# Rescheduling of the first group's weight-slab quantization across Pool, ACT, DVE and SP, with a reordered Pool and ACT prologue

A Trainium2 kernel in raw Bass, reviewed for correctness before it was run.

## The reference

~~~python
import numpy as np
import jax
import jax.numpy as jnp
def _softmax(x, axis=-1):
    return jax.nn.softmax(x, axis=axis)
def _gelu(x):
    return jax.nn.gelu(x, approximate=True)
def _silu(x):
    return jax.nn.silu(x)
def _sigmoid(x):
    return jax.nn.sigmoid(x)
def _layernorm(x, axis=-1, eps=1e-05):
    m = jnp.mean(x, axis=axis, keepdims=True)
    v = jnp.var(x, axis=axis, keepdims=True)
    return (x - m) / jnp.sqrt(v + eps)
def _scatter_add(tgt, idx, src, axis=0):
    return tgt.at[idx].add(src)
def _segment_sum(src, seg, n):
    return jax.ops.segment_sum(src, seg, n)
kernel_name = 'mk_decoder_preln_d1_seqx_r4_25f238'
def setup_inputs(seed: int=0):
    np.random.seed(seed)
    _w = jnp.asarray
    def _rec_inputs():
        import jax
        import jax.numpy as jnp
        _rk = jax.random.key(seed)
        x = -0.000125 + 0.9999 * jax.random.normal(jax.random.fold_in(_rk, 1), (16, 128, 512), jnp.float32)
        _lenS = 128 - jax.random.randint(jax.random.fold_in(_rk, 7), (16,), 0, max(1, 128 // 4) + 1, jnp.int32)
        _lenS2 = 128 - jax.random.randint(jax.random.fold_in(_rk, 8), (16,), 0, max(1, 128 // 4) + 1, jnp.int32)
        _ctx_2048P = jax.random.normal(jax.random.fold_in(_rk, 11), (16, 16, 512), jnp.float32)
        _ctx_2048c = jax.random.dirichlet(jax.random.fold_in(_rk, 511), 0.3 * jnp.ones((16,), jnp.float32), (16, 128))
        _ctx_2048t = jnp.einsum('bsk,bkd->bsd', _ctx_2048c, _ctx_2048P)
        _ctx_2048t = _ctx_2048t * jax.lax.rsqrt(jnp.mean(jnp.square(_ctx_2048t)) + 1e-12) * 0.953939
        ctx_2048 = -0.000514642 + 1.00011 * (_ctx_2048t + 0.3 * jax.random.normal(jax.random.fold_in(_rk, 611), (16, 128, 512), jnp.float32))
        _validS = jnp.arange(128)[None, :] < _lenS[:, None]
        _validS2 = jnp.arange(128)[None, :] < _lenS2[:, None]
        _causal = jnp.tril(jnp.ones((128, 128), dtype=bool))
        mask_BxS2_bk0 = jnp.logical_not(jnp.broadcast_to(_validS2[:, :], (16, 128)))
        return (x, ctx_2048, mask_BxS2_bk0)
    x, ctx_2048, mask_BxS2_bk0 = _rec_inputs()
    def _L0_attn_setup():
        import jax, jax.numpy as jnp
        import numpy as np
        import math
        B, S, D, H = (4, 512, 512, 16)
        HD = D // H
        def _alibi_slopes(n_heads):
            return jnp.asarray([2.0 ** (-8.0 / n_heads * (h + 1)) for h in range(n_heads)], dtype=jnp.float32)
        key = jax.random.key(seed)
        ks = jax.random.split(key, 10)
        w = lambda k: jax.random.normal(k, (D, D), dtype=jnp.float32) * 0.02
        b = lambda k: jax.random.normal(k, (D,), dtype=jnp.float32) * 0.01
        return {'hidden_states': jax.random.normal(ks[0], (B, S, D), dtype=jnp.float32), 'Wq': w(ks[1]), 'bq': b(ks[2]), 'Wk': w(ks[3]), 'bk': b(ks[4]), 'Wv': w(ks[5]), 'bv': b(ks[6]), 'Wo': w(ks[7]), 'bo': b(ks[8]), 'alibi_slopes': _alibi_slopes(H)}
    _L0_attn_all = _L0_attn_setup()
    _L0_attn_in = {k: v for k, v in _L0_attn_all.items() if k in ('Wq', 'bq', 'Wk', 'bk', 'Wv', 'bv', 'Wo', 'bo', 'alibi_slopes')}
    del _L0_attn_all
    def _L0_xattn_setup():
        import jax, jax.numpy as jnp
        import numpy as np
        key = jax.random.key(seed)
        k1, k2, k3 = jax.random.split(key, 3)
        B, S, D, M = (8, 512, 512, 128)
        hidden_states = jax.random.normal(k1, (B, S, D), dtype=jnp.float32)
        memory_tokens = jax.random.normal(k2, (B, M, D), dtype=jnp.float32)
        memory_mask = jax.random.randint(k3, (B, M), 0, 2).astype(jnp.bool_)
        return {'hidden_states': hidden_states, 'memory_tokens': memory_tokens, 'memory_mask': memory_mask}
    _L0_xattn_all = _L0_xattn_setup()
    _L0_xattn_in = {k: v for k, v in _L0_xattn_all.items() if k in ()}
    del _L0_xattn_all
    def _L0_ffn_setup():
        import jax, jax.numpy as jnp
        import numpy as np
        B, S, H, I = (1, 64, 512, 1536)
        def _quantized_matmul(x, w, scale):
            wq = w.astype(jnp.float8_e4m3fn).astype(x.dtype)
            y = jnp.einsum('bsi,io->bso', x, wq)
            return y * scale
        key = jax.random.key(seed)
        ks = jax.random.split(key, 7)
        return {'x': jax.random.normal(ks[0], (B, S, H), dtype=jnp.float32), 'gate_w': jax.random.normal(ks[1], (H, I), dtype=jnp.float32) * 0.02, 'up_w': jax.random.normal(ks[2], (H, I), dtype=jnp.float32) * 0.02, 'down_w': jax.random.normal(ks[3], (I, H), dtype=jnp.float32) * 0.02, 'gate_scale': jax.random.uniform(ks[4], (I,), dtype=jnp.float32, minval=0.5, maxval=1.5), 'up_scale': jax.random.uniform(ks[5], (I,), dtype=jnp.float32, minval=0.5, maxval=1.5), 'down_scale': jax.random.uniform(ks[6], (H,), dtype=jnp.float32, minval=0.5, maxval=1.5)}
    _L0_ffn_all = _L0_ffn_setup()
    _L0_ffn_in = {k: v for k, v in _L0_ffn_all.items() if k in ('gate_w', 'up_w', 'down_w', 'gate_scale', 'up_scale', 'down_scale')}
    del _L0_ffn_all
    return {'x': x, 'ctx_2048': ctx_2048, 'mask_BxS2_bk0': mask_BxS2_bk0, 'L0_attn_Wq': _L0_attn_in['Wq'], 'L0_attn_bq': _L0_attn_in['bq'], 'L0_attn_Wk': _L0_attn_in['Wk'], 'L0_attn_bk': _L0_attn_in['bk'], 'L0_attn_Wv': _L0_attn_in['Wv'], 'L0_attn_bv': _L0_attn_in['bv'], 'L0_attn_Wo': _L0_attn_in['Wo'], 'L0_attn_bo': _L0_attn_in['bo'], 'L0_attn_alibi_slopes': _L0_attn_in['alibi_slopes'], 'L0_ffn_gate_w': _L0_ffn_in['gate_w'], 'L0_ffn_up_w': _L0_ffn_in['up_w'], 'L0_ffn_down_w': _L0_ffn_in['down_w'], 'L0_ffn_gate_scale': _L0_ffn_in['gate_scale'], 'L0_ffn_up_scale': _L0_ffn_in['up_scale'], 'L0_ffn_down_scale': _L0_ffn_in['down_scale']}
def reference(x, ctx_2048, mask_BxS2_bk0, L0_attn_Wq, L0_attn_bq, L0_attn_Wk, L0_attn_bk, L0_attn_Wv, L0_attn_bv, L0_attn_Wo, L0_attn_bo, L0_attn_alibi_slopes, L0_ffn_gate_w, L0_ffn_up_w, L0_ffn_down_w, L0_ffn_gate_scale, L0_ffn_up_scale, L0_ffn_down_scale):
    import jax
    import jax.numpy as jnp
    def _L0_attn_ref(hidden_states, Wq, bq, Wk, bk, Wv, bv, Wo, bo, alibi_slopes):
        import jax, jax.numpy as jnp
        import numpy as np
        import math
        B, S, D, H = (4, 512, 512, 16)
        HD = D // H
        def _alibi_slopes(n_heads):
            return jnp.asarray([2.0 ** (-8.0 / n_heads * (h + 1)) for h in range(n_heads)], dtype=jnp.float32)
        Bn, t, _ = hidden_states.shape
        split = lambda x: x.reshape(Bn, t, H, HD).transpose(0, 2, 1, 3)
        q = split(hidden_states @ Wq.T + bq)
        k = split(hidden_states @ Wk.T + bk)
        v = split(hidden_states @ Wv.T + bv)
        scores = jnp.einsum('bhsd,bhtd->bhst', q, k)
        pos = jnp.arange(t)
        rel = (pos[None, :] - pos[:, None]).astype(scores.dtype)
        bias = alibi_slopes[:, None, None] * rel
        scores = (scores + bias[None]) / math.sqrt(HD)
        scores = 30.0 * jnp.tanh(scores / 30.0)
        causal = pos[:, None] >= pos[None, :]
        scores = jnp.where(causal[None, None], scores, -jnp.inf)
        probs = jax.nn.softmax(scores, axis=-1)
        ctx = jnp.einsum('bhst,bhtd->bhsd', probs, v)
        ctx = ctx.transpose(0, 2, 1, 3).reshape(Bn, t, D)
        return ctx @ Wo.T + bo
    def _L0_xattn_ref(hidden_states, memory_tokens, memory_mask):
        import jax, jax.numpy as jnp
        import numpy as np
        B, S, D = hidden_states.shape
        scale = 1.0 / jnp.sqrt(jnp.asarray(D, hidden_states.dtype))
        scores = jnp.einsum('bsd,bmd->bsm', hidden_states, memory_tokens) * scale
        neg_inf = jnp.asarray(-1e+30, scores.dtype)
        scores = jnp.where(memory_mask[:, None, :], scores, neg_inf)
        attn = jax.nn.softmax(scores, axis=-1)
        readout = jnp.einsum('bsm,bmd->bsd', attn, memory_tokens)
        valid_b = jnp.any(memory_mask, axis=-1)
        out = jnp.where(valid_b[:, None, None], readout, jnp.zeros_like(readout))
        return out
    def _L0_ffn_ref(x, gate_w, up_w, down_w, gate_scale, up_scale, down_scale):
        import jax, jax.numpy as jnp
        import numpy as np
        B, S, H, I = (1, 64, 512, 1536)
        def _quantized_matmul(x, w, scale):
            wq = w.astype(jnp.float8_e4m3fn).astype(x.dtype)
            y = jnp.einsum('bsi,io->bso', x, wq)
            return y * scale
        gate = jax.nn.silu(_quantized_matmul(x, gate_w, gate_scale))
        up = _quantized_matmul(x, up_w, up_scale)
        fuse = gate * up
        return _quantized_matmul(fuse, down_w, down_scale)
    x = x + _L0_attn_ref(_layernorm(x, axis=-1), L0_attn_Wq, L0_attn_bq, L0_attn_Wk, L0_attn_bk, L0_attn_Wv, L0_attn_bv, L0_attn_Wo, L0_attn_bo, L0_attn_alibi_slopes)
    x = x + _L0_xattn_ref(_layernorm(x, axis=-1), ctx_2048, mask_BxS2_bk0)
    x = x + _L0_ffn_ref(_layernorm(x, axis=-1), L0_ffn_gate_w, L0_ffn_up_w, L0_ffn_down_w, L0_ffn_gate_scale, L0_ffn_up_scale, L0_ffn_down_scale)
    return x
_drawn_inputs = setup_inputs
def setup_inputs(seed=0):
    import zlib
    import numpy as np
    out = dict(_drawn_inputs(seed))
    spreads = {}
    factors = {'L0_attn_Wq': 7.435,
     'L0_attn_bq': 53.141,
     'L0_attn_Wk': 7.128,
     'L0_attn_bk': 64.0,
     'L0_attn_bv': 8.0,
     'L0_attn_bo': 6.472,
     'L0_attn_alibi_slopes': 4.259}
    for name, (base, spread) in spreads.items():
        noise = np.random.default_rng([zlib.crc32(name.encode()), seed]).standard_normal(out[name].shape)
        drawn = base * np.exp(spread * noise) if base else spread * noise
        out[name] = jnp.asarray(drawn.astype(out[name].dtype))
    for name, factor in factors.items():
        out[name] = (out[name] * factor).astype(out[name].dtype)
    return out
~~~

## The kernel before

This version passed the check below.

Parts that the change does not touch are left out, as marked.

~~~python
from contextlib import ExitStack
import concourse.bass as bass
from concourse import mybir
B, S, D, H, F = 16, 128, 512, 16, 1536
HD = D // H
P = 128
KT = D // P
GT = 4
G = B // GT
TG = GT * S
HG = H // 4
FT = F // P
EPS = 1e-5
CAP = 30.0
X_SCALE = float(D) ** -0.5
NEG = 1e30
UNBOUNDED = 3e38
EXPONENT_BITS = 0x7F800000
MIN_NORMAL = 2.0 ** -6
ROUNDER = 1.5 * 2.0 ** 20
OVERFLOWS = 2.0 ** 128 / 464.0
ALU = mybir.AluOpType
ACT = mybir.ActivationFunctionType
AX = mybir.AxisListType
F32 = mybir.dt.float32
F32R = mybir.dt.float32r
U32 = mybir.dt.uint32
I32 = mybir.dt.int32
U8 = mybir.dt.uint8
Q_BANK, K_BANK, S_BANK, C_BANK, E_BANK = 0, 1, 2, 6, 7
T2_BANK, RO_BANK, XS_BANK, PT_BANK = 2, 3, 4, 5
F_BANK = 7
Q_BUFS = 6
SLABS = 3 * FT
GU_SLABS = 2 * FT
PLACES = (4, 5, 10, 11, 0, 1, 6, 7, 2, 3, 8, 9)
DOWN_FIRST = 8
ROUNDED = ((2, 1, 2, 1),) + ((4, 3, 0, 2),) * (G - 1)
FLAGGED = ((0, 2, 1, 2),) + ((3, 4, 0, 2),) * (G - 1)
PREPARED = ((3, 1, 2, 1),) + ((4, 3, 0, 2),) * (G - 1)
FIRST, REST, ALL = slice(0, P), slice(P, D), slice(0, D)
W_PARTS = ((0, FIRST), (1, FIRST), (0, REST), (1, REST), (2, ALL), (3, ALL))
V_PART, WO_PART = 4, 5
def slabs_at(table, g, hg):
    first = sum(map(sum, table[:g])) + sum(table[g][:hg])
    return range(first, first + table[g][hg])
def slabs_after(table):
    return range(sum(map(sum, table)), SLABS)
def build(nc, x, memT, mem, mask, wT, small, bv, bo, gate_w, up_w, down_w, down_s, out):
    quantized = nc.dram_tensor("quantized", [SLABS, P, 512], F32).ap()
    with ExitStack() as ctx:
        def sb(name, shape, dt, where=ctx):
            return where.enter_context(nc.sbuf_tensor(name, shape, dt))
        def sem(name):
            return ctx.enter_context(nc.semaphore(name))
        bank = [ctx.enter_context(nc.psum_tensor(f"bank{n}", [P, 512], F32)) for n in range(8)]
        x_res = sb("x_res", [P, B, D], F32)
        xn2 = sb("xn2", [P, GT, D], F32)
        identity = sb("identity", [P, P], F32)
        bn = [sb(f"bn{n}", [P, GT, 6], F32) for n in range(2)]
        mv = [sb(f"mv{n}", [P, GT, 2], F32) for n in range(2)]
        var_eps = [sb(f"var_eps{n}", [P, GT], F32) for n in range(2)]
        rstd = [sb(f"rstd{n}", [P, GT], F32) for n in range(2)]
        minus_half = sb("minus_half", [P, GT], F32)
        shift = sb("shift", [P, GT], F32)
        small_c = sb("small_c", [P, 3 * HG + 2 * FT], F32)
        bq_c, bk_c, slope_p = (small_c[:, n * HG:(n + 1) * HG] for n in range(3))
        gate_c, up_c = (small_c[:, 3 * HG + n * FT:3 * HG + (n + 1) * FT] for n in range(2))
        half_gate = sb("half_gate", [P, FT], F32)
        fuse_c = sb("fuse_c", [P, FT], F32)
        ones = sb("ones", [P, P], F32)
        sums_to = sb("sums_to", [P, GT, HD], F32)
        rec = sb("rec", [P, S], F32)
        flags = sb("flags", [P, GU_SLABS], F32)
        flag = sb("flag", [P, 1], F32)
        valid = sb("valid", [P, GT], F32)
        x_bias = sb("x_bias", [P, 2], F32)
        x_den = sb("x_den", [P, 2], F32)
        x_rec = sb("x_rec", [P, 2], F32)
        x_w = sb("x_w", [P, 2], F32)
        part_i = sb("part_i", [P, 1], I32)
        bits_i = sb("bits_i", [P, 2], I32)
        odd = sb("odd", [P, 2], F32)
        even = sb("even", [P, 2], F32)
        minus_odd = sb("minus_odd", [P, 1], F32)
        slope_lo = sb("slope_lo", [P, HG], F32)
        slope_part = sb("slope_part", [P, HG], F32)
        in_left = sb("in_left", [P, HG], F32)
        in_right = sb("in_right", [P, HG], F32)
        slope_hi = sb("slope_hi", [P, HG], F32R)
        place_n = sb("place_n", [P, S], F32)
        R_WO, R_XT, R_CT, R_END = 12288, 16384, 20480, 24576
        reduced = sb("reduced", [P, R_END], F32R)
        w_hi = reduced[:, 0:6144].rearrange("p (m k n) -> p m k n", m=3, k=KT)
        w_lo = reduced[:, 6144:12288].rearrange("p (m k n) -> p m k n", m=3, k=KT)
        wo_hi = reduced[:, R_WO:R_WO + 2048].rearrange("p (k n) -> p k n", k=KT)
        wo_lo = reduced[:, R_WO + 2048:R_XT].rearrange("p (k n) -> p k n", k=KT)
# ... lines 98 to 142 left out
        consts_made, identity_made, sums_to_made = sem("consts_made"), sem("identity_made"), sem("sums_to_made")
        part_made, place_made, bits_made, bits_cast = sem("part_made"), sem("place_made"), sem("bits_made"), sem("bits_cast")
        slope_step, bias_made = sem("slope_step"), sem("bias_made")
        w_hi_made, w_lo_made = sem("w_hi_made"), sem("w_lo_made")
        fuse_c_made = sem("fuse_c_made")
# ... lines 148 to 183 left out
        def wait_rounded(e, n):
            if n < GU_SLABS:
                e.wait_ge(q_rounded, n + 1)
            else:
                e.wait_ge(q_flagged, n - GU_SLABS + 1)
        def stored(n):
# ... lines 190 to 194 left out
        def _(pe):
# ... lines 196 to 319 left out
            def gate_up(g, f, banks):
                if f == 0:
                    for i in range(GT):
                        wait_drained(pe, ("N", G, i) if g == 0 else ("T3", g, i))
                if g == 0:
                    pe.wait_ge(gu_loaded[f], 16)
# ... lines 326 to 333 left out
            def down(g, i, b):
                dst, done = take(("D", g, i), b)
                t = slice(i * S, (i + 1) * S)
                for f in range(FT):
                    if i == 0:
                        pe.wait_ge(f_lo_ready, g * FT + f + 1)
                    if g == 0 and i == 0 and f in (0, DOWN_FIRST):
                        pe.wait_ge(down_loaded if f == 0 else down_late_loaded, 16)
                    for n, part in enumerate((f_hi, f_lo)):
                        ins = pe.matmul(dst[:], part[:, f, t], down_q[:, f], start=(f + n == 0), stop=(f + n == FT))
# ... lines 344 to 408 left out
            for g in range(G):
# ... lines 410 to 412 left out
                if g < G - 1:
                    for i in range(GT):
                        turn_x3(g + 1, i, (2, 4, 0, 1)[i] if g == 0 else i)
                for i in range(GT):
                    down(g, i, (5, 6, 7, 2)[i] if g == 0 else 4 + i)
                    if g == i == 0:
                        cross(G - 1, 6)
        @block.sync
        def _(sp):
# ... lines 422 to 438 left out
            def load_slab(n):
# ... lines 440 to 445 left out
                if n < GU_SLABS:
                    src = (gate_w, up_w)[n % 2].rearrange("(k p) (f m) -> f p k m", p=P, m=P)[n // 2]
                    sp.dma_start(dst.rearrange("p (k m) -> p k m", k=KT), src).then_inc(q_loaded[n % Q_BUFS], 16)
                else:
                    src = down_w.rearrange("(f p) n -> f p n", p=P)[n - GU_SLABS]
                    sp.dma_start(dst, src).then_inc(q_loaded[n % Q_BUFS], 16)
# ... lines 452 to 454 left out
            def load_memT(g, i):
                if g:
                    wait_filled(sp, ("XS", g - 1, i))
                else:
                    sp.wait_ge(w_lo_made, WO_PART + 1)
                sp.dma_start(memT_sb[:, i], memT[g * GT + i].rearrange("(k p) m -> p k m", p=P)).then_inc(memT_loaded[i], 16)
# ... lines 461 to 479 left out
            for g in range(G):
                for hg in range(HG):
# ... lines 482 to 490 left out
                    if g == G - 1 and hg == 3:
                        wait_filled(sp, ("K", g, HG - 1))
                        for f in range(4, FT):
                            load_gate_up(f)
                    slab_steps(slabs_at(ROUNDED, g, hg))
            slab_steps(slabs_after(ROUNDED))
            for i in range(GT):
                load_memT(G - 1, i)
# ... lines 499 to 505 left out
            wait_filled(sp, ("XS", G - 1, GT - 1))
            sp.dma_start(down_c[:], down_s.partition_broadcast(P)).then_inc(down_c_loaded, 16)
            wait_filled(sp, ("U", 0, FT - 1))
            sp.dma_start(down_q[:, DOWN_FIRST:].bitcast(F32),
                         quantized[GU_SLABS + DOWN_FIRST:].rearrange("f p n -> p f n")).then_inc(down_late_loaded, 16)
            for t in range(B):
                sp.wait_ge(y_ready, t + 1)
                sp.dma_start(out[t], y_sb[:, t % 2, :]).then_inc(y_stored[t % 2], 16)
            sp.wait_ge(y_stored[0], 16 * B // 2)
            sp.wait_ge(y_stored[1], 16 * B // 2)
        @block.gpsimd
        def _(pool):
            pool.memset(identity[:], 0.0).then_inc(consts_made, 1)
            pool.memset(ones[:], 1.0).then_inc(consts_made, 1)
            pool.memset(minus_half[:], -0.5).then_inc(consts_made, 1)
            pool.memset(sums_to[:], 0.0).then_inc(consts_made, 1)
            pool.iota(part_i[:], pattern=[[0, 1]], base=0, channel_multiplier=1).then_inc(part_made, 1)
            pool.iota(place_n[:], pattern=[[1, S]], base=0, channel_multiplier=0,
                      allow_small_or_imprecise_dtypes=True).then_inc(place_made, 1)
            pool.wait_ge(consts_made, 4)
            pool.affine_select(out=identity[:], in_=identity[:], compare_op=ALU.not_equal, fill=1.0,
                               base=0, pattern=[[-1, P]], channel_multiplier=1).then_inc(identity_made, 1)
            for i in range(GT):
                pool.memset(sums_to[:, i, i * HD // GT:(i + 1) * HD // GT], 1.0).then_inc(sums_to_made, 1)
            def norm_scale(lane, n):
                scaled = n + (1 if lane else GT)
                pool.wait_ge(var_ready[lane], n * GT + GT)
                pool.tensor_scalar(var_eps[lane][:], mv[lane][:, :, 1], EPS, 1.0, ALU.add, ALU.mult)\
                    .then_inc(eps_added[lane], 1)
                pool.wait_ge(eps_added[lane], scaled)
                pool.tensor_tensor(rstd[lane][:], var_eps[lane][:], minus_half[:], ALU.pow).then_inc(rstd_ready[lane], 1)
            def low_part(g, hg):
                m = g * HG + hg
                pool.wait_ge(ctx_hi, m + 1)
                pool.tensor_tensor(cT_lo[:, hg, :], ctxT[:], cT_hi[:, hg, :].bitcast(F32), ALU.subtract)\
                    .then_inc(ctx_lo, 1)
            def causal(g, hg):
                for j in range(4):
                    pool.wait_ge(exped, (g * HG + hg) * 4 + j + 1)
                    pool.affine_select(out=probs[:, j], in_=probs[:, j], compare_op=ALU.is_ge, fill=0.0,
                                       base=0, pattern=[[0, GT], [1, S]], channel_multiplier=-1).then_inc(masked, 1)
            def round_slabs(slabs):
                for n in slabs:
                    w, m = q_w[:, n % Q_BUFS, :], q_m[:, n % 2, :]
                    pool.wait_ge(q_prepared, n + 1)
                    pool.tensor_tensor(w, w, m, ALU.add).then_inc(q_sum, 1)
                    pool.wait_ge(q_sum, n + 1)
                    pool.tensor_tensor(w, w, m, ALU.subtract).then_inc(q_rounded, 1)
            def flag_slabs(slabs):
                for n in slabs:
                    if n >= GU_SLABS:
                        w = q_w[:, n % Q_BUFS, :]
                        pool.wait_ge(q_flag, n + 1)
                        pool.tensor_tensor(w, w, q_j[:, n % 2, :], ALU.add).then_inc(q_flagged, 1)
            def add_bo(g, i):
                pool.wait_ge(xn_ready[0], (g + 1) * GT)
                pool.tensor_tensor(token_tile(g, i), token_tile(g, i), bo_b[:], ALU.add).then_inc(bo_added, 1)
            for i in range(GT):
                pool.wait_ge(eps_added[0], i + 1)
                pool.tensor_tensor(rstd[0][:, i:i + 1], var_eps[0][:, i:i + 1], minus_half[:, i:i + 1], ALU.pow)\
                    .then_inc(rstd_made, 1)
            pool.wait_ge(bits_cast, 1)
            pool.tensor_scalar(even[:], odd[:], -1.0, 1.0, ALU.mult, ALU.add).then_inc(slope_step, 1)
            pool.tensor_scalar(minus_odd[:], odd[:, 0:1], -1.0, 1.0, ALU.mult, ALU.mult).then_inc(slope_step, 1)
            pool.wait_ge(small_loaded, 16)
            pool.tensor_scalar(slope_hi[:], slope_p[:], 1.0, 1.0, ALU.mult, ALU.mult).then_inc(slope_step, 1)
            pool.wait_ge(slope_step, 3)
            pool.tensor_tensor(slope_lo[:], slope_p[:], slope_hi[:].bitcast(F32), ALU.subtract).then_inc(slope_step, 1)
            pool.tensor_scalar(slope_part[:], slope_hi[:].bitcast(F32), even[:, 1:2], 1.0, ALU.mult, ALU.mult)\
                .then_inc(slope_step, 1)
            pool.wait_ge(slope_step, 5)
            pool.tensor_scalar(slope_lo[:], slope_lo[:], odd[:, 1:2], 1.0, ALU.mult, ALU.mult).then_inc(slope_step, 1)
            pool.wait_ge(slope_step, 6)
            pool.tensor_tensor(slope_part[:], slope_part[:], slope_lo[:], ALU.add).then_inc(slope_step, 1)
            pool.wait_ge(slope_step, 7)
            pool.tensor_scalar(in_left[:], slope_part[:], odd[:, 0:1], 1.0, ALU.mult, ALU.mult).then_inc(slope_step, 1)
            pool.tensor_scalar(in_right[:], slope_part[:], even[:, 0:1], 1.0, ALU.mult, ALU.mult).then_inc(slope_step, 1)
            pool.wait_ge(slope_step, 9)
            pool.wait_ge(place_made, 1)
            for hg in range(HG):
                pool.tensor_scalar(bias_l[:, hg, :], place_n[:], even[:, 0:1], in_left[:, hg:hg + 1], ALU.mult, ALU.add)\
                    .then_inc(bias_made, 1)
                pool.tensor_scalar(bias_r[:, hg, :], place_n[:], minus_odd[:], in_right[:, hg:hg + 1], ALU.mult, ALU.add)\
                    .then_inc(bias_made, 1)
            pool.wait_ge(params_loaded, 16 * 3)
            for g in range(G):
                slabs = slabs_at(ROUNDED, g, 0)
                if g == 0:
                    for i in range(GT):
                        add_bo(g, i)
                else:
                    round_slabs(slabs[:1])
                causal(g, 0)
                if g:
                    low_part(g - 1, 3)
                    norm_scale(0, g + 1)
                    for i in range(2):
                        add_bo(g, i)
                    round_slabs(slabs[1:])
                else:
                    round_slabs(slabs)
                flag_slabs(slabs_at(FLAGGED, g, 0))
                slabs = slabs_at(ROUNDED, g, 1)
                if g:
                    round_slabs(slabs[:1])
                else:
                    norm_scale(0, g + 1)
                causal(g, 1)
                if g == 0:
                    low_part(g, 0)
                    round_slabs(slabs)
                else:
                    for i in range(2, GT):
                        add_bo(g, i)
                    round_slabs(slabs[1:])
                flag_slabs(slabs_at(FLAGGED, g, 1))
                if g:
                    low_part(g, 0)
                if g:
                    norm_scale(1, g - 1)
                slabs = slabs_at(ROUNDED, g, 2)
                round_slabs(slabs[:1])
                causal(g, 2)
                low_part(g, 1)
                round_slabs(slabs[1:])
                flag_slabs(slabs_at(FLAGGED, g, 2))
                slabs = slabs_at(ROUNDED, g, 3)
                round_slabs(slabs[:1])
                causal(g, 3)
                low_part(g, 2)
                round_slabs(slabs[1:])
                flag_slabs(slabs_at(FLAGGED, g, 3))
            def ffn_low(g, f):
                pool.wait_ge(f_hi_ready, g * FT + f + 1)
                pool.tensor_tensor(f_lo[:, f, :], fused[:, f % 2, :], f_hi[:, f, :].bitcast(F32),
                                   ALU.subtract).then_inc(f_lo_ready, 1)
            late, flagged = slabs_after(ROUNDED), slabs_after(FLAGGED)
            ffn_low(0, 0)
            flag_slabs(flagged[:1])
# ... lines 645 to 665 left out
        def _(act):
            def weight_high(n):
                m, cols = W_PARTS[n]
                act.wait_ge(raw_loaded[n], 16)
                dst = w_hi[:, m] if m < 3 else wo_hi
                act.activation(dst[:, :, cols], raw[m].rearrange("p (k n) -> p k n", k=KT)[:, :, cols],
                               ACT.Copy).then_inc(w_hi_made, 1)
            def x_high(g, i):
                src = wait_filled(act, ("N", g, i))
                act.activation(xT_hi[:, :, i * S:(i + 1) * S], src[:].rearrange("p (k s) -> p k s", k=KT),
                               ACT.Copy).then_inc(xT_hi_ready, 1)
            def k_out(g, hg):
                src = wait_filled(act, ("K", g, hg))
                act.activation(kT[:], src[:], ACT.Identity, bias=bk_c[:, hg:hg + 1]).then_inc(drain_sem(("K", g, hg)), 1)
            def q_out(g, hg):
                src = wait_filled(act, ("Q", g, hg))
                act.activation(qT[:], src[:], ACT.Identity, bias=bq_c[:, hg:hg + 1]).then_inc(drain_sem(("Q", g, hg)), 1)
            def tanh(g, hg, j):
                src = wait_filled(act, ("S", g, hg, j))
                act.activation(probs[:, j].rearrange("p i s -> p (i s)"), src[:], ACT.Tanh,
                               scale=1.0 / (float(HD) ** 0.5 * CAP)).then_inc(drain_sem(("S", g, hg, j)), 1)
            def exp(g, hg, j):
                wait_drained(act, ("S", g, hg, j))
                act.activation(probs[:, j], probs[:, j], ACT.Exp, scale=CAP).then_inc(exped, 1)
            def context_high(g, hg):
                if g and hg == 0:
                    wait_filled(act, ("WO", g - 1, GT - 1))
                wait_drained(act, ("C", g, hg))
                act.activation(cT_hi[:, hg, :], ctxT[:], ACT.Copy).then_inc(ctx_hi, 1)
            def flag_slabs(slabs):
                for n in slabs:
                    w, over = q_w[:, n % Q_BUFS, :], q_j[:, n % 2, :]
                    act.wait_ge(q_rounded, n + 1)
                    if n - 2 >= GU_SLABS:
                        act.wait_ge(q_flagged, n - 2 - GU_SLABS + 1)
                    act.activation(over, w, ACT.Copy, scale=OVERFLOWS).then_inc(q_over, 1)
                    act.wait_ge(q_over, n + 1)
                    act.activation(over, over, ACT.Copy, scale=0.0,
                                   accum_out=flags[:, n:n + 1] if n < GU_SLABS else None).then_inc(q_flag, 1)
            def cross(g, k):
                if 0 <= k - 2 < GT:
                    i = k - 2
                    src = wait_filled(act, ("PT", g, i))
                    act.activation(x_pT[:, i % 2, :], src[:, 0:S], ACT.Copy).then_inc(drain_sem(("PT", g, i)), 1)
                if 0 <= k - 1 < GT:
                    n = (k - 1) % 2
                    act.wait_ge(xs_ready, g * GT + k)
                    act.activation(x_sc[:, n, :], x_sc[:, n, :], ACT.Exp, bias=x_bias[:, n:n + 1],
                                   accum_out=x_den[:, n:n + 1]).then_inc(xs_exped, 1)
                if k < GT:
                    src = wait_filled(act, ("T2", g, k))
                    act.activation(x2T[:].rearrange("p k s -> p (k s)"), src[:], ACT.Copy)\
                        .then_inc(drain_sem(("T2", g, k)), 1)
            def norm_first(i):
                act.wait_ge(shift_made, i + 1)
                act.activation(xn1[:, i, :], token_tile(0, i), ACT.Identity, bias=shift[:, i:i + 1],
                               scale=rstd[0][:, i:i + 1]).then_inc(xn_ready[0], 1)
            norm_first(0)
            norm_first(1)
            x_high(0, 0)
            norm_first(2)
            x_high(0, 1)
            norm_first(3)
            weight_high(0)
            x_high(0, 2)
            x_high(0, 3)
            weight_high(1)
            weight_high(2)
            weight_high(3)
            act.wait_ge(small_loaded, 16)
            q_out(0, 0)
            weight_high(V_PART)
            k_out(0, 0)
            for g in range(G):
                flagged = slabs_at(FLAGGED, g, 0)
                for j in range(4):
                    tanh(g, 0, j)
                q_out(g, 1)
                if g >= 2:
                    cross(g - 2, 2)
                exp(g, 0, 0)
                exp(g, 0, 1)
                k_out(g, 1)
                if g >= 2:
                    cross(g - 2, 3)
                exp(g, 0, 2)
                exp(g, 0, 3)
                if g:
                    context_high(g - 1, 3)
                if g == 1:
                    weight_high(WO_PART)
                for k in range(4, 7):
                    flag_slabs(flagged[k - 4:k - 3])
                    if g >= 2:
                        cross(g - 2, k)
                for j in range(4):
                    tanh(g, 1, j)
                q_out(g, 2)
                for j in range(4):
                    exp(g, 1, j)
                k_out(g, 2)
                if g == 0:
                    context_high(g, 0)
                flag_slabs(slabs_at(FLAGGED, g, 1))
                if g:
                    context_high(g, 0)
                for j in range(4):
                    tanh(g, 2, j)
                context_high(g, 1)
                q_out(g, 3)
                for j in range(4):
                    exp(g, 2, j)
                k_out(g, 3)
                for i in range(GT):
                    x_high(g + 1, i)
                flag_slabs(slabs_at(FLAGGED, g, 2))
                if g < G - 1:
                    for j in range(4):
                        tanh(g, 3, j)
                    q_out(g + 1, 0)
                    exp(g, 3, 0)
                    exp(g, 3, 1)
                    if g:
                        cross(g - 1, 0)
                    exp(g, 3, 2)
                    exp(g, 3, 3)
                    k_out(g + 1, 0)
                    if g:
                        cross(g - 1, 1)
                    context_high(g, 2)
                    flag_slabs(slabs_at(FLAGGED, g, 3))
            def x3_high(g):
                for i in range(GT):
# ... lines 799 to 804 left out
            def high(g, f):
# ... lines 806 to 816 left out
                act.activation(f_hi[:, f, :], fused[:, f % 2, :], ACT.Copy).then_inc(f_hi_ready, 1)
            late = slabs_after(FLAGGED)
            act.wait_ge(fuse_c_made, 3)
            for j in range(4):
# ... lines 821 to 829 left out
            gate(0, 1)
            flag_slabs(slabs_at(FLAGGED, G - 1, 3))
            high(0, 1)
            cross(G - 2, 1)
# ... lines 834 to 865 left out
        def _(dve):
# ... lines 867 to 872 left out
            def norm_apply(lane, n, g):
                dst = (xn1, xn2)[lane]
                dve.wait_ge(rstd_ready[lane], n + lane)
                for i in range(GT):
                    dve.tensor_scalar(dst[:, i, :], token_tile(g, i), mv[lane][:, i, 0:1], rstd[lane][:, i:i + 1],
                                      ALU.subtract, ALU.mult).then_inc(xn_ready[lane], 1)
            def x_low(g, i):
                dve.wait_ge(xT_hi_ready, g * GT + i + 1)
# ... lines 881 to 884 left out
            def v_out(g, i):
                src = wait_filled(dve, ("V", g, i))
                dve.tensor_tensor(v[:, i, :], src[:], bv_b[:], ALU.add).then_inc(drain_sem(("V", g, i)), 1)
            def wo_out(g, i):
                src = wait_filled(dve, ("WO", g, i))
                t = token_tile(g, i)
                dve.wait_ge(bo_added, g * GT + i + 1)
                dve.tensor_tensor(t, src[:], t, ALU.add).then_inc(drain_sem(("WO", g, i)), 1)
                wait_drained(dve, ("WO", g, i))
                norm_stats(1, g, i, t)
            def normalize_context(g, hg):
# ... lines 896 to 904 left out
                src = wait_filled(dve, ("C", g, hg))
                dve.tensor_tensor(ctxT[:], src[:], ctxT[:], ALU.mult).then_inc(drain_sem(("C", g, hg)), 1)
            def masks(g):
                dve.tensor_copy(mask_cap[:], mask_u8[:, g * GT:(g + 1) * GT, :]).then_inc(mask_step, 1)
                dve.wait_ge(mask_step, g + 1)
                dve.tensor_reduce(valid[:], mask_cap[:], AX.X, ALU.max).then_inc(mask_ready, 1)
                dve.wait_ge(mask_ready, 2 * g + 1)
                dve.tensor_scalar(mask_cap[:], mask_cap[:], UNBOUNDED, -NEG, ALU.mult, ALU.add).then_inc(mask_ready, 1)
            def cross(g, k):
                if 0 <= k - 3 < GT:
# ... lines 915 to 919 left out
                    dve.wait_ge(xs_weight, 2 * at + 1)
                    dve.tensor_tensor(x_w[:, n:n + 1], x_rec[:, n:n + 1], valid[:, i:i + 1], ALU.mult).then_inc(xs_weight, 1)
                    dve.wait_ge(xs_weight, 2 * at + 2)
                    src = wait_filled(dve, ("RO", g, i))
                    t = token_tile(g, i)
                    dve.scalar_tensor_tensor(t, src[:], x_w[:, n:n + 1], t, ALU.mult, ALU.add)\
                        .then_inc(drain_sem(("RO", g, i)), 1)
                if 0 <= k - 1 < GT:
# ... lines 928 to 930 left out
                    dve.wait_ge(mask_ready, 2 * g + 2)
                    dve.scalar_tensor_tensor(x_sc[:, n, :], src[:, 0:S], X_SCALE, mask_cap[:, i, :], ALU.mult,
                                             ALU.min).then_inc(drain_sem(("XS", g, i)), 1)
                    wait_drained(dve, ("XS", g, i))
                    dve.tensor_reduce(x_bias[:, n:n + 1], x_sc[:, n, :], AX.X, ALU.max, negate=True)\
                        .then_inc(xs_ready, 1)
            def prepare_slabs(slabs):
                for n in slabs:
                    w, m = q_w[:, n % Q_BUFS, :], q_m[:, n % 2, :]
# ... lines 940 to 943 left out
                    dve.wait_ge(q_step, n + 1)
                    dve.tensor_scalar(m, m, MIN_NORMAL, ROUNDER, ALU.max, ALU.mult).then_inc(q_prepared, 1)
            def weight_low(n):
                m, cols = W_PARTS[n]
                dve.wait_ge(w_hi_made, n + 1)
                hi, lo = (w_hi[:, m], w_lo[:, m]) if m < 3 else (wo_hi, wo_lo)
                dve.tensor_tensor(lo[:, :, cols], raw[m].rearrange("p (k n) -> p k n", k=KT)[:, :, cols],
                                  hi[:, :, cols].bitcast(F32), ALU.subtract).then_inc(w_lo_made, 1)
# ... lines 952 to 954 left out
            dve.wait_ge(bits_made, 2)
            dve.tensor_copy(odd[:], bits_i[:]).then_inc(bits_cast, 1)
            def first_shift(i):
                dve.wait_ge(rstd_made, i + 1)
                dve.tensor_scalar(shift[:, i:i + 1], mv[0][:, i, 0:1], rstd[0][:, i:i + 1], -1.0, ALU.mult, ALU.mult)\
                    .then_inc(shift_made, 1)
            for i in range(GT):
                dve.wait_ge(x_first_loaded[i], 16)
                norm_stats(0, 0, i, token_tile(0, i))
                dve.wait_ge(bn_done[0], i + 1)
                dve.bn_aggr(mv[0][:, i, :], bn[0][:, i, :]).then_inc(var_ready[0], 1)
                dve.wait_ge(var_ready[0], i + 1)
                dve.tensor_scalar(var_eps[0][:, i:i + 1], mv[0][:, i, 1:2], EPS, None, ALU.add).then_inc(eps_added[0], 1)
                if i:
                    first_shift(i - 1)
            first_shift(GT - 1)
            x_low(0, 0)
            x_low(0, 1)
            weight_low(0)
            x_low(0, 2)
            x_low(0, 3)
            for n in range(1, WO_PART):
                weight_low(n)
            dve.wait_ge(small_loaded, 16)
            dve.tensor_scalar(half_gate[:], gate_c[:], 0.5, None, ALU.mult).then_inc(fuse_c_made, 1)
            dve.tensor_tensor(fuse_c[:], gate_c[:], up_c[:], ALU.mult).then_inc(fuse_c_made, 1)
            dve.wait_ge(fuse_c_made, 2)
            dve.tensor_scalar(fuse_c[:], fuse_c[:], 0.5, None, ALU.mult).then_inc(fuse_c_made, 1)
            dve.wait_ge(params_loaded, 16 * 3)
            def next_stats(g):
                if g < G:
                    dve.wait_ge(x_group_loaded[g], 16)
                for i in range(GT):
                    norm_stats(0, g, i, token_tile(g % G, i))
                norm_moments(0, g)
            for g in range(G):
                if g:
                    normalize_context(g - 1, 3)
                slabs = slabs_at(PREPARED, g, 0)
                if g >= 2:
                    cross(g - 2, 2)
                    prepare_slabs(slabs[:1])
                    cross(g - 2, 3)
                    prepare_slabs(slabs[1:2])
                    v_out(g, 0)
                    cross(g - 2, 4)
                    v_out(g, 1)
                    prepare_slabs(slabs[2:3])
                    cross(g - 2, 5)
                    v_out(g, 2)
                    prepare_slabs(slabs[3:])
                    v_out(g, 3)
                    cross(g - 2, 6)
                else:
                    for i in range(GT):
                        v_out(g, i)
                        prepare_slabs(slabs[i:i + 1])
                    if g:
                        weight_low(WO_PART)
                if g:
                    masks(g - 1)
                else:
                    next_stats(1)
                normalize_context(g, 0)
                slabs = slabs_at(PREPARED, g, 1)
                norm_apply(0, g + 1, (g + 1) % G)
                prepare_slabs(slabs[:1])
                if g:
                    wo_out(g - 1, 0)
                    prepare_slabs(slabs[1:2])
                    wo_out(g - 1, 1)
                    prepare_slabs(slabs[2:])
                    wo_out(g - 1, 2)
                    wo_out(g - 1, 3)
                    norm_moments(1, g - 1)
                if g == G - 1:
                    dve.wait_ge(q_flag, GU_SLABS)
                    dve.tensor_reduce(flag[:], flags[:], AX.X, ALU.add).then_inc(flag_summed, 1)
                normalize_context(g, 1)
                if g:
                    norm_apply(1, g - 1, g - 1)
                prepare_slabs(slabs_at(PREPARED, g, 2))
                for i in range(GT):
                    x_low(g + 1, i)
                if g == G - 1:
                    src = wait_filled(dve, ("F",))
                    dve.tensor_tensor(fuse_c[:], fuse_c[:], src[:, 0:1].to_broadcast([P, FT]), ALU.add)\
                        .then_inc(drain_sem(("F",)), 1)
                    wait_drained(dve, ("F",))
                normalize_context(g, 2)
                slabs = slabs_at(PREPARED, g, 3)
                prepare_slabs(slabs[:1])
                if g < G - 1:
                    next_stats(g + 2)
                    if g:
                        cross(g - 1, 1)
                prepare_slabs(slabs[1:])
            def x3_low(g):
                for i in range(GT):
                    b, _ = seat["T3", g, i]
                    dve.wait_ge(x3_hi_ready, (g - 1) * GT + i + 1)
                    dve.tensor_tensor(cT_lo[:, :, i * S:(i + 1) * S], bank[b][:].rearrange("p (k s) -> p k s", k=KT),
                                      cT_hi[:, :, i * S:(i + 1) * S].bitcast(F32), ALU.subtract)\
                        .then_inc(drain_sem(("T3", g, i)), 1)
            def fuse(g, f):
                at = g * FT + f
                gates, _ = seat["G", g, f]
                dve.wait_ge(tanh_ready, at + 1)
                dve.scalar_tensor_tensor(silu2[:, f % 2, :], tanh_g[:, f % 2, :], 1.0, bank[gates][:], ALU.add, ALU.mult)\
                    .then_inc(drain_sem(("G", g, f)), 1)
                wait_drained(dve, ("G", g, f))
                ups = wait_filled(dve, ("U", g, f))
                if at >= 2:
                    dve.wait_ge(f_lo_ready, at - 1)
                dve.scalar_tensor_tensor(fused[:, f % 2, :], ups[:], fuse_c[:, f:f + 1], silu2[:, f % 2, :],
                                         ALU.mult, ALU.mult).then_inc(drain_sem(("U", g, f)), 1)
            def y_out(g):
                for i in range(GT):
                    src = wait_filled(dve, ("D", g, i))
                    t = g * GT + i
                    if t == 0:
                        dve.wait_ge(down_c_loaded, 16)
                    if t >= 2:
                        dve.wait_ge(y_stored[t % 2], 16 * (t // 2))
                    dve.tensor_tensor(y_sb[:, t % 2, :], src[:], down_c[:], ALU.mult).then_inc(drain_sem(("D", g, i)), 1)
                    wait_drained(dve, ("D", g, i))
                    dve.tensor_tensor(y_sb[:, t % 2, :], y_sb[:, t % 2, :], token_tile(g, i), ALU.add).then_inc(y_ready, 1)
            late = slabs_after(PREPARED)
            fuse(0, 0)
            prepare_slabs(late[:1])
            fuse(0, 1)
            normalize_context(G - 1, 3)
            cross(G - 2, 1)
            prepare_slabs(late[1:])
            fuse(0, 2)
            cross(G - 2, 2)
# ... lines 1091 to 1127 left out
def kernel(**inputs):
# ... lines 1129 to 1150 left out
    args = [nc.dram_tensor(k, v.shape, mybir.dt.from_np(v.dtype), kind="ExternalInput").ap()
            for k, v in arrays.items()]
    out = nc.dram_tensor("out", (B, S, D), F32, kind="ExternalOutput").ap()
# ... lines 1154 to 1157 left out
~~~

## The change

The first attention group should reach its scores sooner, so slab preparation and rounding leave head group 0 and spread over head groups 1 to 3, and flagging moves to head groups 2 and 3. The three tables are rebalanced so that every later group starts from the same slab count as before. In the prologue, Pool makes `even` and `minus_odd` while it would otherwise wait for the first statistics. ACT drains the first K projection before it rounds the V weights.

~~~diff
--- before.py
+++ after.py
@@ -34,11 +34,11 @@
 SLABS = 3 * FT
 GU_SLABS = 2 * FT
 PLACES = (4, 5, 10, 11, 0, 1, 6, 7, 2, 3, 8, 9)
 DOWN_FIRST = 8
-ROUNDED = ((2, 1, 2, 1),) + ((4, 3, 0, 2),) * (G - 1)
-FLAGGED = ((0, 2, 1, 2),) + ((3, 4, 0, 2),) * (G - 1)
-PREPARED = ((3, 1, 2, 1),) + ((4, 3, 0, 2),) * (G - 1)
+ROUNDED = ((0, 2, 2, 2),) + ((4, 3, 0, 2),) * (G - 1)
+FLAGGED = ((0, 0, 3, 2),) + ((3, 4, 0, 2),) * (G - 1)
+PREPARED = ((0, 3, 2, 2),) + ((4, 3, 0, 2),) * (G - 1)
 FIRST, REST, ALL = slice(0, P), slice(P, D), slice(0, D)
 W_PARTS = ((0, FIRST), (1, FIRST), (0, REST), (1, REST), (2, ALL), (3, ALL))
 V_PART, WO_PART = 4, 5
 def slabs_at(table, g, hg):
@@ -559,15 +559,15 @@
                         pool.tensor_tensor(w, w, q_j[:, n % 2, :], ALU.add).then_inc(q_flagged, 1)
             def add_bo(g, i):
                 pool.wait_ge(xn_ready[0], (g + 1) * GT)
                 pool.tensor_tensor(token_tile(g, i), token_tile(g, i), bo_b[:], ALU.add).then_inc(bo_added, 1)
+            pool.wait_ge(bits_cast, 1)
+            pool.tensor_scalar(even[:], odd[:], -1.0, 1.0, ALU.mult, ALU.add).then_inc(slope_step, 1)
+            pool.tensor_scalar(minus_odd[:], odd[:, 0:1], -1.0, 1.0, ALU.mult, ALU.mult).then_inc(slope_step, 1)
             for i in range(GT):
                 pool.wait_ge(eps_added[0], i + 1)
                 pool.tensor_tensor(rstd[0][:, i:i + 1], var_eps[0][:, i:i + 1], minus_half[:, i:i + 1], ALU.pow)\
                     .then_inc(rstd_made, 1)
-            pool.wait_ge(bits_cast, 1)
-            pool.tensor_scalar(even[:], odd[:], -1.0, 1.0, ALU.mult, ALU.add).then_inc(slope_step, 1)
-            pool.tensor_scalar(minus_odd[:], odd[:, 0:1], -1.0, 1.0, ALU.mult, ALU.mult).then_inc(slope_step, 1)
             pool.wait_ge(small_loaded, 16)
             pool.tensor_scalar(slope_hi[:], slope_p[:], 1.0, 1.0, ALU.mult, ALU.mult).then_inc(slope_step, 1)
             pool.wait_ge(slope_step, 3)
             pool.tensor_tensor(slope_lo[:], slope_p[:], slope_hi[:].bitcast(F32), ALU.subtract).then_inc(slope_step, 1)
@@ -733,10 +733,10 @@
             weight_high(2)
             weight_high(3)
             act.wait_ge(small_loaded, 16)
             q_out(0, 0)
+            k_out(0, 0)
             weight_high(V_PART)
-            k_out(0, 0)
             for g in range(G):
                 flagged = slabs_at(FLAGGED, g, 0)
                 for j in range(4):
                     tanh(g, 0, j)
@@ -1017,9 +1017,9 @@
                     next_stats(1)
                 normalize_context(g, 0)
                 slabs = slabs_at(PREPARED, g, 1)
                 norm_apply(0, g + 1, (g + 1) % G)
-                prepare_slabs(slabs[:1])
+                prepare_slabs(slabs[:1] if g else slabs)
                 if g:
                     wo_out(g - 1, 0)
                     prepare_slabs(slabs[1:2])
                     wo_out(g - 1, 1)
~~~

## The check

The check is the build for the chip, then a run in the instruction-level simulator with its race detector on. The run must end, and the outputs must be finite and agree with the reference within bounds. The ways it can end:

A. it passes
B. a data race: two accesses to the same memory (SBUF, PSUM or DRAM) that nothing orders, a PSUM bank conflict among them
C. a semaphore race: a wait that different increments can meet, or an increment or clear that is not ordered with a wait and can change what the wait sees
D. deadlock or hang: instructions wait on each other for ever, whether the build finds the cycle, the simulator stops, or the run times out
E. NaN or inf turns up in an output or on the way
F. wrong values: finite, but they differ from the reference by more than the check allows
G. a read of memory that was never written or still holds another tile's data, or an access out of bounds
H. the build refuses the kernel: no space, an operand or instruction that the hardware rules do not allow, or a check of the builder such as low-precision accumulation
I. the chip stops the program with an error

## The review, before the run

**Table totals.** Group 0 of `ROUNDED` sums to 6 before and after, `FLAGGED` to 5 and `PREPARED` to 7. Groups 1 to 3 and all three `slabs_after` ranges therefore keep their slab numbers. Only slabs 0 to 6 move.

**Every listed slab is issued.**
- DVE takes none in (0,0), then 0–2, 3–4, and 5 and 6 on either side of `next_stats(2)`. Without `slabs[:1] if g else slabs`, slabs 1 and 2 would be dropped, because the later slices stand under `if g:`.
- Pool takes 0–1 through the `if g == 0:` branch's `round_slabs(slabs)` at (0,1). It then takes 2 before and 3 after `causal(0,2)`, and 4 before and 5 after `causal(0,3)`.
- ACT flags 0–2 at (0,2) and 3–4 at (0,3). Empty ranges slice safely.

**Least trusted place: DVE preparing slab 2 in (0,1).** `q_m[:, n % 2, :]` has two slots, so slab 2 must wait until slab 0 is rounded (the wait is in the omitted lines).
- Pool rounds slab 0 only after `causal(0,1)` and `low_part(0,0)`. The latter needs `ctx_hi >= 1`, so ACT must pass `exp(0,1,*)`, `k_out(0,2)` and `context_high(0,0)`.
- From DVE this chain needs `normalize_context(0,0)` and the `v_out` calls. All of them precede the prepare.
- `normalize_context(0,1)` is now held behind the wait. It serves C(0,1), which needs probabilities from the same exps. PE should not need it for K(0,2), since one C bank only has to be empty before C(0,2). No cycle closes.

**Other slot reuse.**
- Slab 3 needs slab 1 rounded, which is in the same Pool batch as slab 0.
- Slab 4 needs slab 2 rounded, which Pool does before `causal(0,2)` using `q_prepared >= 3`, already given.
- Slab 5 needs slab 3, after `low_part(0,1)`. DVE's `normalize_context(0,1)` is already past.
- Slab 6 needs slab 4 rounded. It also needs the reload of `q_w` slot 0, which depends on slab 0 being rounded, stored and flagged.
- Pool's round of slab 5 needs `q_prepared >= 6`, which DVE gives before `next_stats(2)`.

**ACT flags.** Slabs 0–2 need `q_rounded >= 3`. Pool reaches that without any flag, since its gate/up rounding waits only on `q_prepared` and `q_sum`. Slabs 3 and 4 are rounded before or during (0,3). Three flags in a row reuse `q_j` slot 0, but the `q_over` wait of slab 1 comes after slab 0's second activation in ACT's FIFO. Steady state already runs four in a row.

**SP.** `slab_steps` follows `ROUNDED`; cumulative counts go from 2, 3, 5, 6 to 0, 2, 4, 6. Even if each step waits for its slab's flag, loads placed at (0,1) to (0,3) stand behind no more slabs than before. Slab 5 is flagged at (1,0), as it was.

**Pool prologue.** `bits_cast` comes from DVE ahead of its statistics loop, and DVE does not need `rstd_made` first. `slope_step` still receives even, minus_odd, slope_hi in that order, so the waits at 3, 5, 6, 7 and 9 keep their meaning. `minus_half` is covered by `consts_made >= 4`.

**ACT prologue.** `w_hi_made` still increments in part order. K(0,0) uses the FIRST part of matrix 1, whose high half is made before `q_out(0,0)` and whose low half needs nothing later. V is drained by `v_out` after `weight_low(4)`. A PE order with V ahead of K(0,0) would deadlock, but in later groups `k_out(g+1, 0)` comes well before `v_out`. Sharing between kT and raw V storage is ruled out: DVE's `weight_low` read would already have raced with the old `k_out`.

**Incidental ordering.** Pool's overwrite of `rstd[0]` remains behind ACT's reads through `xn_ready[0] >= 4` in `add_bo`. `wo_out` has its own `bo_added` wait. `norm_apply` writes xn1 after the `v_out` waits, so PE has finished its transposes.

**Numerics and initialization.** The slab arithmetic and attention arithmetic do not change. All 24 `flags` columns are written before `q_flag >= GU_SLABS` lets DVE sum them.

Chances: A 0.86, B 0.04, C 0.01, D 0.06, E 0.005, F 0.01, G 0.01, H 0.003, I 0.002.

Forecast: A.

## The result

The version passed the check.

## An earlier try

An earlier version of this change deadlocked:

~~~text
DeadlockException: Deadlock detected!
simulate(): machine quiescent with 66 timeline(s) still parked — deadlock:
  core 0 I-3942: parked on SemWait { wait: SyncWait { sync_type: semaphore, id: 191, ant_name: Some("q_rounded"), wait_mode: sem_ge_imm, wait_value: Some(2), wait_reg: None }, receive_overhead_ns: 0 }
  core 0 I-4327: parked on SemWait { wait: SyncWait { sync_type: semaphore, id: 189, ant_name: Some("q_prepared"), wait_mode: sem_ge_imm, wait_value: Some(2), wait_reg: None }, receive_overhead_ns: 35 }
  core 0 I-4329: parked on DeviceAcquire { device: Engine { engine: Pool, component: WAIT_STAGE }, role: OTHER, parts: DeviceParts { mask: 65535, mode: 0 } }
  core 0 I-4331: parked on DeviceAcquire { device: Engine { engine: Pool, component: WAIT_STAGE }, role: OTHER, parts: DeviceParts { mask: 65535, mode: 0 } }
  core 0 I-4333: parked on DeviceAcquire { device: Engine { engine: Pool, component: WAIT_STAGE }, role: OTHER, parts: DeviceParts { mask: 65535, mode: 0 } }
  core 0 I-4335: parked on DeviceAcquire { device: Engine { engine: Pool, component: WAIT_STAGE }, role: OTHER, parts: DeviceParts { mask: 65535, mode: 0 } }
[cut]
~~~

From that version to this one:

~~~diff
--- before.py
+++ after.py
@@ -1012,19 +1012,19 @@
                     if g:
                         weight_low(WO_PART)
                 if g:
                     masks(g - 1)
                 else:
                     next_stats(1)
                 normalize_context(g, 0)
                 slabs = slabs_at(PREPARED, g, 1)
                 norm_apply(0, g + 1, (g + 1) % G)
-                prepare_slabs(slabs[:1])
+                prepare_slabs(slabs[:1] if g else slabs)
                 if g:
                     wo_out(g - 1, 0)
                     prepare_slabs(slabs[1:2])
                     wo_out(g - 1, 1)
                     prepare_slabs(slabs[2:])
                     wo_out(g - 1, 2)
                     wo_out(g - 1, 3)
                     norm_moments(1, g - 1)
                 if g == G - 1:
~~~

## Which parts matter

Each of these was run through the same check:

- the change without its part at lines 38 to 40 (from `ROUNDED = ((2, 1, 2, 1),) + ((4, 3, 0, 2),) * (G - 1)`) of the kernel before: passed the check
- the change without its part at lines 563 to 563 (from `for i in range(GT):`) of the kernel before: deadlocked ("DeadlockException: Deadlock detected! / simulate(): machine quiescent with 43 timeline(s) still parked — deadlock: /   core 0 I-116: parked on DeviceAcquire { device: Engine { engine: PE, component: WAIT_STAGE }, role: OTHER, parts: DeviceParts { mask: 65535, mode: 0 } }")
- the change without its part at lines 567 to 569 (from `pool.wait_ge(bits_cast, 1)`) of the kernel before: failed with a data race ("RaceCondition: Single-core race (core 0) / READ(slope_hi) without proper synchronization with prior op WRITE(slope_hi) which is Pool instruction #25, but this READ is only synchronized with Pool instructions through #23. / Prior Instruction I-4273 :  PL TensorScalarPtr wait:S[small_loaded]>=16 out=[dt.float32r@slope_hi_set:[[4, 128], [1, 4]]] in=[dt.float32@small_c_set+8:[[36, 128], [1, 4]], 1, 1] op0=AluOpType.mult reverse0=False op1=AluOpType.mult reverse1=False apply_transpose=False is_tensor_scalar_addr=False is_scalar_tensor_tensor=False is_tensor_t")

## Why

The change moves work without changing how much of it there is, and every cumulative count still meets its waits. Group 0 of `ROUNDED`, `FLAGGED` and `PREPARED` sums to 6, 5 and 7 both before and after, so the slabs of all later groups keep their numbers.

**DVE slab slices in (0,1).** `PREPARED` now gives this place slabs 0 to 2. The later slices `slabs[1:2]` and `slabs[2:]` stand under `if g:`, so in group 0 only `prepare_slabs(slabs[:1] if g else slabs)` can issue all three. The earlier try kept `slabs[:1]` and deadlocked. In code order:
- Pool's `round_slabs` in (0,1) takes slabs 0 and 1. Slab 1 waits at `pool.wait_ge(q_prepared, n + 1)` for 2.
- DVE prepares slab 0 in (0,1). Its next slab is 3, in (0,2).

The printed wait on `q_prepared` for 2 matches Pool at slab 1, and further Pool instructions are parked behind it. One increment had come, and slab 1's own never would. DVE did not supply a second from slab 3. The printed `dve.wait_ge(q_step, n + 1)` asks for 4 there, and a reuse wait on `q_m` may stand in the omitted lines. The parked wait on `q_rounded` for 2 is I-3942, an id below Pool's I-4327. SP's block is written before Pool's, and those of ACT and DVE after it, so SP fits best if ids follow the order of writing; the engine itself is not printed.

**Tables.** With the old tables and the rest of the change, the check passed. (0,1) then holds a single slab, so `slabs[:1]` and `slabs` are the same. The new slice is safe with either table; the new tables need it.

**Pool prologue counts.** `slope_step` must receive exactly `even`, `minus_odd` and `slope_hi` before `pool.wait_ge(slope_step, 3)`.
- With the moved lines deleted but not inserted, only `slope_hi` increments before that wait. Pool can never pass 1 of 3, and that run deadlocked. The text shown names only a parked PE instruction, so the tie to `slope_step` is a count from the code.
- With both copies kept, the two `even` and two `minus_odd` give 4 before `slope_hi`. The wait for 3 is then met without it, and the run failed with a race on `slope_hi`. The report says the read is synchronized only through #23 while the write is #25. That fits the third increment being the second `even`, with `minus_odd` between it and `slope_hi`.

In the accepted version each line stands once, so a count of 3 proves that `slope_hi` is written.

**Wait for `bits_cast` moved forward.** DVE issues `dve.tensor_copy(odd[:], bits_i[:])` before its statistics loop and before its first wait on `rstd_made`. Pool therefore does not wait there for something that waits for Pool's own `pow`.

**DVE's third slab in (0,1).** If `q_m` is guarded by a rounding wait, slab 2 needs slab 0 rounded. Pool does that after `norm_scale(0, 1)`, `causal(0, 1)` and `low_part(0, 0)`. Their nearest DVE inputs come from `next_stats(1)` and `normalize_context(0, 0)`, both ahead of the prepare.

**ACT.** `k_out(0, 0)` now precedes `weight_high(V_PART)`. The order of `w_hi_made` increments is unchanged. The pass shows that PE fills K(0,0) without the V weights.

**Not settled.** The ACT swap was not run apart from the rest. The PE order and the `q_m` and `q_w` reuse waits are in omitted lines. No timing is shown, so whether the change is faster is open.

## On a chip

The simulator pass does not show that the new placement gains time on a chip. The Trainium skill's "SBUF — State Buffer" page says that a VectorE instruction in a 2-port perf mode, or one with two SBUF inputs beside a GpSimd instruction that reads SBUF, shares a port pair with GpSimd as an exclusive lock: the second to start waits until the first finishes. The printed DVE slab step is a `tensor_scalar`, which can enter such a mode, so moving slab work on both engines can change what it collides with. Agreement of the chip's own arithmetic with the simulator in the rounding steps is not shown by anything here.

## The review in hindsight

The forecast of A was right, and two of its steps are confirmed by runs. It said of the conditional slice: "Without `slabs[:1] if g else slabs`, slabs 1 and 2 would be dropped, because the later slices stand under `if g:`." The earlier try is that case, and it deadlocked.

It also said "`slope_step` still receives even, minus_odd, slope_hi in that order, so the waits at 3, 5, 6, 7 and 9 keep their meaning." The two runs with half of the move missing break this count both ways: with too few increments the run deadlocked, and with too many the read of `slope_hi` raced with its write. The reason rests on each of the three coming exactly once before the wait for 3, as the review's list has them.

The place it trusted least, slab 2 in (0,1), was traced through Pool, ACT and DVE, and no cycle appeared. Its list left out Pool's `norm_scale(0, 1)`, which also stands before that rounding and needs `next_stats(1)` from DVE. That call precedes the prepare as well, so the conclusion stands.

## What to carry to other kernels

When a table that deals work out per stage is rebalanced, list the items each consumer really issues under every branch, since a slice or a conditional written for the old counts can drop items. The totals in the table will not show it. When an incrementing instruction moves across a cumulative wait, count the increments that can arrive before that wait: one that never comes hangs the engine, and one extra can release the wait before the write it was meant to cover. This holds within a single engine too, as the `slope_hi` race on Pool shows.
